# A change to a kernel

A Trainium2 kernel in raw Bass for eight cores. Each change is traced through the code before it is run; then its result is given, and at the end why.

## The inputs

From the reference program:

~~~python
kernel_name = 'mk_recurrent_d1_jaxref_1024_8783a4'
~~~

The reference program's inputs, by name, type and shape, before any split over the cores:

~~~text
L0_attn_x: float32 [8, 4096, 1024]
L0_attn_decay_logit: float32 [1024]
L0_attn_W: float32 [1024, 1024]
L0_attn_b: float32 [1024]
L0_attn_conv_w: float32 [1024, 1, 5]
L0_attn_conv_b: float32 [1024]
L0_ffn_cn_w1: float32 [1024, 1024]
L0_ffn_cn_b1: float32 [1024]
L0_ffn_cn_w2: float32 [1024, 512]
L0_ffn_cn_b2: float32 [512]
L0_ffn_cn_w3: float32 [512, 256]
L0_ffn_cn_b3: float32 [256]
L0_ffn_cn_w4: float32 [256, 1]
L0_ffn_cn_b4: float32 [1]
L0_ffn_gc_w1: float32 [1024, 512]
L0_ffn_gc_b1: float32 [512]
L0_ffn_gc_w2: float32 [512, 256]
L0_ffn_gc_b2: float32 [256]
L0_ffn_gc_w3: float32 [256, 1]
L0_ffn_gc_b3: float32 [1]
L0_ffn_adaptive_range: float32 [1]
~~~

## The kernel

This version passes the check below.

~~~python
import numpy as np
from contextlib import ExitStack
import concourse.bass as bass
import concourse.mybir as mybir
from concourse.bass_utils import run_bass_kernel_spmd
F32 = mybir.dt.float32
BF16 = mybir.dt.bfloat16
AF = mybir.ActivationFunctionType
ALU = mybir.AluOpType
AX = mybir.AxisListType
P = 128
D = 1024
NCH = D // P
T = 4096
TT = 256
NT = T // TT
NB = T // P
EPS = 1e-5
N_CORES = 8
GROUPS = [(0,), (1,), (2, 3), (4, 5), (6, 7), (8, 9), (10, 11), (12, 13), (14,), (15,)]
def group_of(i):
    return [i in g for g in GROUPS].index(True)
SV_DL = 0
SV_BATT = 8
SV_CONVB = 16
SV_B1 = 24
SV_B2 = 32
SV_B3 = 36
SV_GB1 = 38
SV_GB2 = 42
SV_CW = 44
SV_W4 = 84
SV_G3 = 86
SV = 88
def build_nc():
    nc = bass.Bass("TRN2", target_bir_lowering=False)
    xt = nc.dram_tensor("x_t", [NT, P, NCH * TT], F32, kind="ExternalInput").ap()
    xr_h = nc.dram_tensor("x_n", [NT, P, 2 * D], F32, kind="ExternalInput").ap()
    wts_h = nc.dram_tensor("w_ret_t", [4, P, 2 * D], F32, kind="ExternalInput").ap()
    w1_h = nc.dram_tensor("cn_w1", [P, NCH, D], F32, kind="ExternalInput").ap()
    w2_h = nc.dram_tensor("cn_w2", [P, NCH, 512], F32, kind="ExternalInput").ap()
    w3_h = nc.dram_tensor("cn_w3", [P, 4, 256], F32, kind="ExternalInput").ap()
    g1_h = nc.dram_tensor("gc_w1", [P, NCH, 512], F32, kind="ExternalInput").ap()
    g2_h = nc.dram_tensor("gc_w2", [P, 4, 256], F32, kind="ExternalInput").ap()
    sv_h = nc.dram_tensor("svec", [P, SV], F32, kind="ExternalInput").ap()
    sr_h = nc.dram_tensor("srow", [1, 4], F32, kind="ExternalInput").ap()
    yt = nc.dram_tensor("y_t", [NT, P, NCH * TT], F32, kind="ExternalOutput").ap()
    scr = nc.dram_tensor("scr_stats", [NB * 2 * P], F32, kind="Internal").ap()
    uses = [0] * 8
    slot = {}
    held = [None] * 8
    def place(key, bank):
        slot[key] = (bank, uses[bank], held[bank])
        uses[bank] += 1
        held[bank] = key
    held[6] = ("z", 0)
    held[7] = ("z", 1)
    place(("mr", 0), 4)
    place(("mr", 1), 5)
    for j in range(4):
        place(("u", 0, j), (2 * j) % 6)
        place(("v", 0, j), (2 * j + 1) % 6)
    place(("l2", 0, 0, 0), 2)
    place(("l2", 0, 0, 1), 3)
    place(("l3", 0, 0), 4)
    place(("l4", 0, 0), 5)
    for d in range(4):
        place(("a", 0, d), d)
    place("gz", 4)
    place("g1", 5)
    place("g2", 6)
    place("g3", 7)
    for k in range(NT):
        if k > 0:
            place(("a", k, 0), 0)
            place(("a", k, 1), 1)
            place(("a", k, 2), 5)
            place(("a", k, 3), 6)
        place(("l2", k, 1, 0), 2)
        place(("l2", k, 1, 1), 3)
        place(("l3", k, 1), 4)
        place(("l4", k, 1), 7)
        if k + 1 < NT:
            for j in range(4):
                place(("u", k + 1, j), 2 * j)
                place(("v", k + 1, j), 2 * j + 1)
        place(("l2", k, 2, 0), 0)
        place(("l2", k, 2, 1), 1)
        if k + 1 < NT:
            place(("l2", k + 1, 0, 0), 2)
            place(("l2", k + 1, 0, 1), 3)
        place(("l3", k, 2), 4)
        if k + 1 < NT:
            place(("l3", k + 1, 0), 5)
        place(("l4", k, 2), 6)
        if k + 1 < NT:
            place(("l4", k + 1, 0), 7)
    with ExitStack() as ctx:
        e_ = ctx.enter_context
        def sb(name, shape, dt):
            return e_(nc.sbuf_tensor(name, shape, dt))
        def sem(name):
            return e_(nc.semaphore(name))
        wtsb = sb("wtsb", [P, NCH, D], BF16)
        w1b = sb("w1b", [P, NCH, D], BF16)
        w1n = sb("w1n", [P, 4, D], BF16)
        w2b = sb("w2b", [P, NCH, 512], BF16)
        w3b = sb("w3b", [P, 4, 256], BF16)
        w4b = sb("w4b", [P, 2, P], BF16)
        gw2b = sb("gw2b", [P, 4, 256], BF16)
        gw3b = sb("gw3b", [P, 2, P], BF16)
        diag = sb("diag", [P, 40, P], BF16)
        svec = sb("svec_s", [P, SV], F32)
        srb = sb("srb", [P, 4], F32)
        a_t = sb("a_t", [P, NCH], F32)
        a_s = sb("a_s", [P, NCH], F32)
        oma = sb("oma", [P, NCH], F32)
        bsum = sb("bsum", [P, NCH], F32)
        half_b = sb("half_b", [P, 2], F32)
        c0col = sb("c0col", [P, 1], F32)
        c1col = sb("c1col", [P, 1], F32)
        tgf = sb("tgf", [P, 2], F32)
        carry = sb("carry", [P, NCH], F32)
        ones_f = sb("ones_f", [P, P], F32)
        gcvb = sb("gcvb", [P, NCH], BF16)
        gch1b = sb("gch1b", [P, 4], BF16)
        gch2b = sb("gch2b", [P, 2], BF16)
        bnst = sb("bnst", [P, 4, 2, 6], F32)
        sd = sb("sd", [P, NB], F32)
        stat = sb("stat", [P, NB, 2], F32)
        mrT = [sb(f"mrT{i}", [P, 32], F32) for i in range(2)]
        rm = sb("rm", [P, NB], F32)
        rmsum = sb("rmsum", [P, 1], F32)
        MR = sb("MR", [P, 512], F32)
        xn = [sb(f"xn{i}", [P, NCH * TT], F32) for i in range(3)]
        xnb = [sb(f"xnb{i}", [P, NCH, TT + 4], BF16) for i in range(2)]
        scanb = sb("scanb", [P, NCH, TT], F32)
        svb = sb("svb", [P, NCH, TT], BF16)
        Us = sb("Us", [P, NCH, TT], F32)
        Vs = sb("Vs", [P, NCH, TT], F32)
        h1 = [sb(f"h1_{i}", [P, NCH, TT], BF16) for i in range(2)]
        h2 = [sb(f"h2_{i}", [P, 4, TT], BF16) for i in range(2)]
        h3 = [sb(f"h3_{i}", [P, 2, TT], BF16) for i in range(2)]
        pre = sb("pre", [P, 4, 2, TT], F32)
        tk = [sb(f"tk{i}", [P, TT], F32) for i in range(3)]
        kt = [sb(f"kt{i}", [P, TT], F32) for i in range(2)]
        al2 = sb("al2", [P, TT], F32)
        be2 = sb("be2", [P, TT], F32)
        al3 = sb("al3", [P, TT], F32)
        be3 = sb("be3", [P, TT], F32)
        sv_ = [sb(f"sret{i}", [P, NCH * TT], F32) for i in range(2)]
        Zb = sb("Zb", [P, NCH * TT], F32)
        Gb = sb("Gb", [P, NCH * TT], F32)
        xr = [sb(f"xr{i}", [P, NCH * TT], F32) for i in range(2)]
        pb = [e_(nc.psum_tensor(f"pb{i}", [P, 512], F32)) for i in range(8)]
        gw1b = pre[:].rearrange("p a b t -> p (a b t)").bitcast(BF16).rearrange("p (c m) -> p c m", c=NCH)
        ring = [xr[0], xr[1], Zb, Gb, xn[2]]
        z_row = scanb[0:1].rearrange("p c t -> p (c t)")
        spread = scanb[:].rearrange("p c t -> p (c t)")
        ident = Us[:, 0, 0:P]
        def ct(t):
            return t[:].rearrange("p (c t) -> p c t", c=NCH)
        def bl(t):
            return t[:].rearrange("p (b f) -> p b f", b=2)
        s_small = sem("s_small")
        s_w1 = sem("s_w1")
        s_w2 = sem("s_w2")
        s_w3 = sem("s_w3")
        s_g1 = sem("s_g1")
        s_g2 = sem("s_g2")
        s_wst = [sem(f"s_wst{i}") for i in range(2)]
        s_rl = [sem(f"s_rl{i}") for i in range(5)]
        s_x = [sem(f"s_x{i}") for i in range(3)]
        s_mr = sem("s_mr")
        s_scr = sem("s_scr")
        s_xr = [sem(f"s_xr{i}") for i in range(2)]
        s_out = [sem(f"s_out{i}") for i in range(2)]
        s_full = [sem(f"s_full{i}") for i in range(8)]
        s_at = sem("s_at")
        s_set = sem("s_set")
        s_diag = sem("s_diag")
        s_wc = sem("s_wc")
        s_w1n = sem("s_w1n")
        s_id = sem("s_id")
        s_ag = sem("s_ag")
        s_ve = sem("s_ve")
        s_sq = sem("s_sq")
        s_r = sem("s_r")
        s_mrT = sem("s_mrT")
        s_spread = sem("s_spread")
        s_z = sem("s_z")
        s_bn = sem("s_bn")
        s_gd = sem("s_gd")
        s_ga = sem("s_ga")
        s_ln1 = sem("s_ln1")
        s_xn = sem("s_xn")
        s_cast = sem("s_cast")
        s_halo = sem("s_halo")
        s_scan = sem("s_scan")
        s_car = sem("s_car")
        s_sv = sem("s_sv")
        s_ku = sem("s_ku")
        s_uv = sem("s_uv")
        s_h1 = [sem(f"s_h1_{i}") for i in range(3)]
        s_h2 = [sem(f"s_h2_{i}") for i in range(3)]
        s_h3 = [sem(f"s_h3_{i}") for i in range(3)]
        s_tk = [sem(f"s_tk{i}") for i in range(3)]
        s_kd = sem("s_kd")
        s_pm = sem("s_pm")
        s_pre = sem("s_pre")
        s_ev = sem("s_ev")
        s_zm = sem("s_zm")
        s_out3 = sem("s_out3")
        s_tg = sem("s_tg")
        s_f2 = sem("s_f2")
        s_fin = sem("s_fin")
        block = e_(nc.Block())
        def emptied(key):
            if key == "gz":
                return s_gd, 2
            if key in ("g1", "g2", "g3"):
                return s_ga, int(key[1])
            kind, k = key[0], key[1]
            if kind == "z":
                return s_gd, 1
            if kind == "mr":
                return s_xn, k + 1
            if kind == "u":
                return s_ku, 4 * k + key[2] + 1
            if kind == "v":
                return s_uv, 4 * k + key[2] + 1
            if kind == "l2":
                return s_h2[key[2]], 4 * k + 2 * key[3] + 2
            if kind == "l3":
                return s_h3[key[2]], 2 * k + 2
            if kind == "l4":
                return s_tk[key[2]], k + 1
            return s_ev, 4 * k + key[2] + 1
        @block.sync
        def _(sync):
            sync.dma_start(out=svec[:], in_=sv_h).then_inc(s_small, 16)
            sync.dma_start(out=srb[:], in_=sr_h.broadcast_to([P, 4])).then_inc(s_small, 16)
            def ring_load(i):
                if i >= 5:
                    sync.wait_ge(s_z, i - 4)
                sync.dma_start(out=ring[i % 5][:], in_=xr_h[i]).then_inc(s_rl[i % 5], 16)
            def x_load(k):
                sync.dma_start(out=xn[k % 3][:], in_=xt[k]).then_inc(s_x[k % 3], 16)
            def w_load(i):
                if i >= 2:
                    sync.wait_ge(s_wc, i - 1)
                sync.dma_start(out=sv_[i % 2][:], in_=wts_h[i]).then_inc(s_wst[i % 2], 16)
            def mr_load(k):
                if k >= 3:
                    sync.wait_ge(s_xn, k)
                sync.wait_ge(s_scr, 128)
                sync.dma_start(out=MR[:], in_=scr[k * 512:(k + 1) * 512].partition_broadcast(P)).then_inc(s_mr, 16)
            ring_load(0)
            x_load(0)
            ring_load(1)
            ring_load(2)
            x_load(1)
            ring_load(3)
            ring_load(4)
            w_load(0)
            w_load(1)
            for i in range(5, 10):
                ring_load(i)
            w_load(2)
            ring_load(10)
            ring_load(11)
            w_load(3)
            for i in range(12, NT):
                ring_load(i)
            for h in range(2):
                sync.wait_ge(s_mrT, h + 1)
                dst = scr[h * 4096:(h + 1) * 4096].rearrange("(j i q) -> i j q", i=4, q=32)
                for i in range(4):
                    sync.dma_start(out=dst[i], in_=mrT[h][32 * i:32 * i + 32, :]).then_inc(s_scr, 16)
            for k in range(NT + 1):
                if k + 2 < NT:
                    if k == 0:
                        sync.wait_ge(s_z, 15)
                    else:
                        sync.wait_ge(s_out3, k)
                    x_load(k + 2)
                    mr_load(k + 2)
                if k < NT:
                    if k < 2:
                        sync.wait_ge(s_z, NT)
                    else:
                        sync.wait_ge(s_out[k % 2], 16 * (k // 2))
                    sync.dma_start(out=xr[k % 2][:], in_=xt[k]).then_inc(s_xr[k % 2], 16)
                if k >= 1:
                    sync.wait_ge(s_fin, k)
                    sync.dma_start(out=yt[k - 1], in_=xr[(k - 1) % 2][:]).then_inc(s_out[(k - 1) % 2], 16)
            sync.wait_ge(s_out[0], 16 * (NT // 2))
            sync.wait_ge(s_out[1], 16 * (NT // 2))
        @block.gpsimd
        def _(pool):
            pool.dma_start(out=w1b[:], in_=w1_h).then_inc(s_w1, 16)
            pool.memset(ident, 1.0).then_inc(s_id, 1)
            pool.wait_ge(s_id, 1)
            pool.affine_select(out=ident, in_=ident, pattern=[[1, P]], compare_op=ALU.is_equal, fill=0.0,
                               base=0, channel_multiplier=-1).then_inc(s_id, 1)
            pool.wait_ge(s_small, 32)
            for i in range(40):
                d = pool.affine_select(
                    out=diag[:, i, :],
                    in_=svec[:, SV_CW + i:SV_CW + i + 1].broadcast_to([P, P]),
                    pattern=[[1, P]], compare_op=ALU.is_equal, fill=0.0,
                    base=0, channel_multiplier=-1)
            d.then_inc(s_diag, 1)
            def halo(k):
                if k + 1 < NT:
                    pool.wait_ge(s_xn, k + 2)
                    pool.tensor_copy(out=xnb[k % 2][:, :, TT + 2:TT + 4], in_=ct(xn[(k + 1) % 3])[:, :, 0:2])
                    if k >= 1:
                        pool.wait_ge(s_ev, 4 * k)
                    pool.tensor_copy(out=xnb[(k + 1) % 2][:, :, 0:2],
                                     in_=ct(xn[k % 3])[:, :, TT - 2:TT]).then_inc(s_halo, 1)
                else:
                    pool.wait_ge(s_ev, 4 * (k - 1))
                    pool.memset(xnb[k % 2][:, :, TT + 2:TT + 4], 0.0).then_inc(s_halo, 1)
            pool.memset(xnb[0][:, :, 0:2], 0.0)
            pool.wait_ge(s_r, 2)
            pool.dma_start(out=w2b[:], in_=w2_h).then_inc(s_w2, 16)
            pool.dma_start(out=w3b[:], in_=w3_h).then_inc(s_w3, 16)
            halo(0)
            pool.wait_ge(s_r, 4)
            pool.dma_start(out=gw1b, in_=g1_h).then_inc(s_g1, 16)
            pool.dma_start(out=gw2b[:], in_=g2_h).then_inc(s_g2, 16)
            for k in range(1, NT):
                halo(k)
        @block.scalar
        def _(act):
            act.wait_ge(s_small, 32)
            act.activation(out=a_t[:], in_=svec[:, SV_DL:SV_DL + 8], func=AF.Tanh, scale=0.5).then_inc(s_at, 1)
            def filled(key):
                b, before, _ = slot[key]
                act.wait_ge(s_full[b], before + 1)
                return pb[b]
            def root(g):
                a, b = 2 * GROUPS[g][0], 2 * GROUPS[g][-1] + 2
                act.wait_ge(s_ve, g + 1)
                act.activation(out=sd[:, a:b], in_=sd[:, a:b], func=AF.Sqrt).then_inc(s_sq, 1)
            def cast_x(k):
                act.wait_ge(s_xn, k + 1)
                act.activation(out=xnb[k % 2][:, :, 2:TT + 2], in_=ct(xn[k % 3]), func=AF.Copy).then_inc(s_cast, 1)
            def cast_scan(k):
                act.wait_ge(s_scan, k + 1)
                act.activation(out=svb[:], in_=scanb[:], func=AF.Copy).then_inc(s_sv, 1)
            def gelu_u(k, j):
                bank = filled(("u", k, j))
                for m in (0, 1):
                    act.activation(out=h1[1][:, 2 * j + m, :], in_=bank[:, m * TT:(m + 1) * TT], func=AF.Gelu,
                                   bias=svec[:, SV_B1 + 2 * j + m:SV_B1 + 2 * j + m + 1]).then_inc(s_h1[0], 1)
            def keep_uv(k, j):
                bank = filled(("u", k, j))
                if k >= 1:
                    act.wait_ge(s_pre, 8 * (k - 1) + 4 + j + 1)
                act.activation(out=Us[:, 2 * j:2 * j + 2, :], in_=bank[:].rearrange("p (c t) -> p c t", c=2),
                               func=AF.Copy).then_inc(s_ku, 1)
                bank = filled(("v", k, j))
                act.activation(out=Vs[:, 2 * j:2 * j + 2, :], in_=bank[:].rearrange("p (c t) -> p c t", c=2),
                               func=AF.Copy).then_inc(s_uv, 1)
            def gelu_pre(k, c, j):
                n = 8 * k + 4 * (c - 1) + j
                act.wait_ge(s_pre, n + 1)
                for m in (0, 1):
                    act.activation(out=h1[0][:, 2 * j + m, :], in_=pre[:, n % 4, m, :], func=AF.Gelu,
                                   bias=svec[:, SV_B1 + 2 * j + m:SV_B1 + 2 * j + m + 1]).then_inc(s_h1[c], 1)
            def gelu2(k, c, d):
                bank = filled(("l2", k, c, d))
                for m in (0, 1):
                    e = 2 * d + m
                    act.activation(out=h2[c == 0][:, e, :], in_=bank[:, m * TT:(m + 1) * TT], func=AF.Gelu,
                                   bias=svec[:, SV_B2 + e:SV_B2 + e + 1]).then_inc(s_h2[c], 1)
            def gelu3(k, c):
                bank = filled(("l3", k, c))
                for m in (0, 1):
                    act.activation(out=h3[c == 0][:, m, :], in_=bank[:, m * TT:(m + 1) * TT], func=AF.Gelu,
                                   bias=svec[:, SV_B3 + m:SV_B3 + m + 1]).then_inc(s_h3[c], 1)
            def tanh_k(k, c):
                bank = filled(("l4", k, c))
                act.activation(out=tk[c][:], in_=bank[:, 0:TT], func=AF.Tanh, scale=0.5,
                               bias=half_b[:, 0:1]).then_inc(s_tk[c], 1)
            def evict(k, d):
                bank = filled(("a", k, d))
                if d == 0 and k >= 2:
                    act.wait_ge(s_fin, k - 1)
                for m in (0, 1):
                    e = 2 * d + m
                    a = act.activation(out=ct(sv_[k % 2])[:, e, :], in_=bank[:, m * TT:(m + 1) * TT],
                                       func=AF.Identity, bias=bsum[:, e:e + 1])
                a.then_inc(s_ev, 1)
            def tanh_out(k):
                act.wait_ge(s_out3, k + 1)
                if k >= 1:
                    act.wait_ge(s_fin, k)
                act.activation(out=Gb[:], in_=Zb[:], func=AF.Silu).then_inc(s_tg, 1)
            act.wait_ge(s_set, 1)
            root(0)
            root(1)
            cast_x(0)
            root(2)
            for j in range(4):
                gelu_u(0, j)
                keep_uv(0, j)
                if j == 1:
                    root(3)
            root(4)
            cast_x(1)
            cast_scan(0)
            gelu2(0, 0, 0)
            gelu2(0, 0, 1)
            gelu3(0, 0)
            tanh_k(0, 0)
            for g in range(5, 10):
                root(g)
            evict(0, 0)
            evict(0, 1)
            bank = filled("g1")
            for m in range(4):
                a = act.activation(out=gch1b[:, m:m + 1], in_=bank[:, m:m + 1], func=AF.Gelu,
                                   bias=svec[:, SV_GB1 + m:SV_GB1 + m + 1])
            a.then_inc(s_ga, 1)
            evict(0, 2)
            bank = filled("g2")
            for m in range(2):
                a = act.activation(out=gch2b[:, m:m + 1], in_=bank[:, m:m + 1], func=AF.Gelu,
                                   bias=svec[:, SV_GB2 + m:SV_GB2 + m + 1])
            a.then_inc(s_ga, 1)
            evict(0, 3)
            bank = filled("g3")
            act.activation(out=tgf[:, 0:1], in_=bank[:, 0:1], func=AF.Tanh, scale=0.5,
                           bias=half_b[:, 1:2]).then_inc(s_ga, 1)
            for k in range(NT):
                gelu_pre(k, 1, 0)
                if k >= 1:
                    evict(k, 0)
                gelu_pre(k, 1, 1)
                if k >= 1:
                    evict(k, 1)
                gelu_pre(k, 1, 2)
                gelu_pre(k, 1, 3)
                if k >= 1:
                    evict(k, 2)
                    if k + 1 < NT:
                        cast_x(k + 1)
                gelu2(k, 1, 0)
                gelu2(k, 1, 1)
                gelu3(k, 1)
                if k >= 1:
                    evict(k, 3)
                tanh_k(k, 1)
                if k >= 1:
                    tanh_out(k - 1)
                for j in range(4):
                    if k + 1 < NT:
                        gelu_u(k + 1, j)
                    gelu_pre(k, 2, j)
                    if k + 1 < NT:
                        keep_uv(k + 1, j)
                if k + 1 < NT:
                    cast_scan(k + 1)
                gelu2(k, 2, 0)
                gelu2(k, 2, 1)
                if k + 1 < NT:
                    gelu2(k + 1, 0, 0)
                    gelu2(k + 1, 0, 1)
                gelu3(k, 2)
                if k + 1 < NT:
                    gelu3(k + 1, 0)
                tanh_k(k, 2)
                if k + 1 < NT:
                    tanh_k(k + 1, 0)
            tanh_out(NT - 1)
        @block.vector
        def _(dve):
            dve.wait_ge(s_at, 1)
            dve.tensor_scalar(out=a_s[:], in0=a_t[:], scalar1=0.5, scalar2=0.5, op0=ALU.mult, op1=ALU.add)
            dve.tensor_scalar(out=oma[:], in0=a_t[:], scalar1=-0.5, scalar2=0.5, op0=ALU.mult, op1=ALU.add)
            dve.wait_ge(s_small, 32)
            dve.scalar_tensor_tensor(out=bsum[:], in0=svec[:, SV_BATT:SV_BATT + 8], scalar=1.0,
                                     in1=svec[:, SV_CONVB:SV_CONVB + 8], op0=ALU.mult, op1=ALU.add)
            dve.tensor_scalar(out=half_b[:], in0=srb[:, 0:2], scalar1=0.5, scalar2=None, op0=ALU.mult)
            for cc in range(2):
                dve.tensor_copy(out=w4b[:, cc, :], in_=svec[:, SV_W4 + cc:SV_W4 + cc + 1].broadcast_to([P, P]))
                dve.tensor_copy(out=gw3b[:, cc, :], in_=svec[:, SV_G3 + cc:SV_G3 + cc + 1].broadcast_to([P, P]))
            dve.memset(ones_f[:], 1.0)
            dve.memset(carry[:], 0.0).then_inc(s_set, 1)
            dve.wait_ge(s_set, 1)
            def stats(g):
                for i in GROUPS[g]:
                    dve.wait_ge(s_rl[i % 5], 16 * (i // 5 + 1))
                    for b in range(2):
                        for h in range(2):
                            n = dve.bn_stats(out=bnst[:, 2 * (i % 2) + b, h, :],
                                             in_=bl(ring[i % 5])[:, b, h * 512:(h + 1) * 512])
                n.then_inc(s_bn, 1)
                dve.wait_ge(s_bn, g + 1)
                for i in GROUPS[g]:
                    for b in range(2):
                        n = dve.bn_aggr(out=stat[:, 2 * i + b, :], in_=bnst[:, 2 * (i % 2) + b, :, :])
                n.then_inc(s_ag, 1)
                dve.wait_ge(s_ag, g + 1)
                a, b = 2 * GROUPS[g][0], 2 * GROUPS[g][-1] + 2
                dve.tensor_scalar(out=sd[:, a:b], in0=stat[:, a:b, 1], scalar1=float(EPS),
                                  scalar2=None, op0=ALU.add).then_inc(s_ve, 1)
            def inverse(g):
                a, b = 2 * GROUPS[g][0], 2 * GROUPS[g][-1] + 2
                dve.wait_ge(s_sq, g + 1)
                dve.reciprocal(out=stat[:, a:b, 1], in_=sd[:, a:b]).then_inc(s_r, 1)
            def turn(h):
                dve.wait_ge(s_r, group_of(8 * h + 7) + 1)
                dve.transpose(out=mrT[h][:],
                              in_=stat[:, 16 * h:16 * h + 16, :].rearrange("p b s -> p (b s)")).then_inc(s_mrT, 1)
            def spread_out(k):
                dve.wait_ge(s_id, 2)
                dve.wait_ge(s_r, group_of(k) + 1)
                for b in range(2):
                    for s in range(2):
                        n = 4 * k + 2 * b + s
                        i = dve.tensor_scalar(out=spread[:, n * P:(n + 1) * P], in0=ident,
                                              scalar1=stat[:, 2 * k + b, s:s + 1], scalar2=None, op0=ALU.mult)
                i.then_inc(s_spread, 1)
            def normalise(k):
                x4 = xn[k % 3][:].rearrange("p (c b q) -> p c b q", c=NCH, b=2)
                if k < 2:
                    dve.wait_ge(s_full[4 + k], slot[("mr", k)][1] + 1)
                    mr4 = pb[4 + k][:].rearrange("p (b s q) -> p b s q", b=2, s=2)
                else:
                    dve.wait_ge(s_mr, 16 * (k - 1))
                    mr4 = MR[:].rearrange("p (b s q) -> p b s q", b=2, s=2)
                dve.wait_ge(s_x[k % 3], 16 * (k // 3 + 1))
                dve.tensor_sub(out=x4, in0=x4,
                               in1=mr4[:, :, 0, :].unsqueeze(1).broadcast_to([P, NCH, 2, P])).then_inc(s_ln1, 1)
                dve.wait_ge(s_ln1, k + 1)
                dve.tensor_mul(out=x4, in0=x4,
                               in1=mr4[:, :, 1, :].unsqueeze(1).broadcast_to([P, NCH, 2, P])).then_inc(s_xn, 1)
            def scan(k):
                dve.wait_ge(s_xn, max(k + 1, 2))
                if k >= 1:
                    dve.wait_ge(s_sv, k)
                    dve.wait_ge(s_car, k)
                for c in range(NCH):
                    s = dve.tensor_tensor_scan(
                        out=scanb[:, c, :], data0=a_s[:, c:c + 1].broadcast_to([P, TT]),
                        data1=ct(xn[k % 3])[:, c, :], initial=carry[:, c:c + 1], op0=ALU.mult, op1=ALU.add)
                s.then_inc(s_scan, 1)
                dve.wait_ge(s_scan, k + 1)
                dve.tensor_copy(out=carry[:], in_=scanb[:, :, TT - 1]).then_inc(s_car, 1)
            def scale_w(i):
                dve.wait_ge(s_wst[i % 2], 16 * (i // 2 + 1))
                for b in range(2):
                    c = 2 * i + b
                    w = dve.tensor_scalar(out=wtsb[:, c, :], in0=bl(sv_[i % 2])[:, b, :],
                                          scalar1=oma[:, c:c + 1], scalar2=None, op0=ALU.mult)
                w.then_inc(s_wc, 1)
            n_kd = [0]
            def settle(inst):
                inst.then_inc(s_kd, 1)
                n_kd[0] += 1
                dve.wait_ge(s_kd, n_kd[0])
            def pair(t):
                return t[:].unsqueeze(1).broadcast_to([P, 2, TT])
            def whole(t):
                return t[:].unsqueeze(1).broadcast_to([P, NCH, TT])
            def coupling(c):
                return dve.tensor_scalar(out=tk[c][:], in0=tk[c][:], scalar1=c1col[:], scalar2=c0col[:],
                                         op0=ALU.mult, op1=ALU.add)
            def cycle1(k):
                dve.wait_ge(s_tk[0], k + 1)
                settle(coupling(0))
                def mul(j):
                    n = 8 * k + j
                    dve.wait_ge(s_uv, 4 * k + j + 1)
                    if k >= 1:
                        dve.wait_ge(s_h1[2], 8 * (k - 1) + 2 * j + 2)
                    dve.tensor_mul(out=pre[:, n % 4, :, :], in0=pair(tk[0]),
                                   in1=Vs[:, 2 * j:2 * j + 2, :]).then_inc(s_pm, 1)
                def add(j):
                    n = 8 * k + j
                    dve.wait_ge(s_pm, n + 1)
                    dve.tensor_add(out=pre[:, n % 4, :, :], in0=pre[:, n % 4, :, :],
                                   in1=Us[:, 2 * j:2 * j + 2, :]).then_inc(s_pre, 1)
                mul(0)
                for j in range(4):
                    if j + 1 < 4:
                        mul(j + 1)
                    add(j)
            def cycle2(k):
                dve.wait_ge(s_tk[1], k + 1)
                settle(coupling(1))
                dve.tensor_add(out=be2[:], in0=tk[0][:], in1=tk[1][:])
                settle(dve.tensor_mul(out=kt[0][:], in0=tk[0][:], in1=tk[1][:]))
                settle(dve.tensor_scalar(out=al2[:], in0=kt[0][:], scalar1=-1.0, scalar2=1.0,
                                         op0=ALU.mult, op1=ALU.add))
                def mul(j):
                    n = 8 * k + 4 + j
                    dve.wait_ge(s_h1[1], 8 * k + 2 * j + 2)
                    dve.tensor_mul(out=pre[:, n % 4, :, :], in0=pair(al2), in1=Us[:, 2 * j:2 * j + 2, :])
                    dve.tensor_mul(out=Vs[:, 2 * j:2 * j + 2, :], in0=pair(be2),
                                   in1=Vs[:, 2 * j:2 * j + 2, :]).then_inc(s_pm, 1)
                def add(j):
                    n = 8 * k + 4 + j
                    dve.wait_ge(s_pm, n + 1)
                    dve.tensor_add(out=pre[:, n % 4, :, :], in0=pre[:, n % 4, :, :],
                                   in1=Vs[:, 2 * j:2 * j + 2, :]).then_inc(s_pre, 1)
                mul(0)
                for j in range(4):
                    if j + 1 < 4:
                        mul(j + 1)
                    add(j)
            def rotate(k):
                x = xn[k % 3]
                dve.wait_ge(s_tk[2], k + 1)
                settle(coupling(2))
                dve.tensor_mul(out=kt[0][:], in0=tk[2][:], in1=be2[:])
                settle(dve.tensor_mul(out=kt[1][:], in0=tk[2][:], in1=al2[:]))
                dve.tensor_sub(out=al3[:], in0=al2[:], in1=kt[0][:])
                settle(dve.tensor_add(out=be3[:], in0=be2[:], in1=kt[1][:]))
                dve.tensor_mul(out=ct(Zb), in0=whole(al3), in1=ct(x))
                dve.wait_ge(s_halo, k + 1)
                dve.wait_ge(s_cast, k + 1)
                dve.tensor_mul(out=ct(x), in0=whole(be3), in1=ct(x)).then_inc(s_zm, 1)
                dve.wait_ge(s_zm, k + 1)
                dve.tensor_add(out=ct(Zb)[:, 0:2, :], in0=ct(Zb)[:, 0:2, :], in1=ct(x)[:, 4:6, :])
                dve.tensor_sub(out=ct(Zb)[:, 2:4, :], in0=ct(Zb)[:, 2:4, :], in1=ct(x)[:, 6:8, :])
                dve.tensor_sub(out=ct(Zb)[:, 4:6, :], in0=ct(Zb)[:, 4:6, :], in1=ct(x)[:, 0:2, :])
                dve.tensor_add(out=ct(Zb)[:, 6:8, :], in0=ct(Zb)[:, 6:8, :],
                               in1=ct(x)[:, 2:4, :]).then_inc(s_out3, 1)
            def finish(k):
                dve.wait_ge(s_tg, k + 1)
                dve.wait_ge(s_ev, 4 * k + 4)
                dve.tensor_mul(out=Gb[:], in0=Gb[:], in1=sv_[k % 2][:]).then_inc(s_f2, 1)
                dve.wait_ge(s_f2, k + 1)
                dve.wait_ge(s_xr[k % 2], 16 * (k // 2 + 1))
                dve.tensor_add(out=xr[k % 2][:], in0=Gb[:], in1=xr[k % 2][:]).then_inc(s_fin, 1)
            stats(0)
            inverse(0)
            spread_out(0)
            stats(1)
            inverse(1)
            spread_out(1)
            normalise(0)
            dve.wait_ge(s_w1, 16)
            dve.tensor_scalar(out=w1n[:], in0=w1b[:, 2:6, :], scalar1=-1.0, scalar2=None,
                              op0=ALU.mult).then_inc(s_w1n, 1)
            stats(2)
            inverse(2)
            normalise(1)
            scan(0)
            stats(3)
            inverse(3)
            scale_w(0)
            scale_w(1)
            stats(4)
            inverse(4)
            turn(0)
            stats(5)
            inverse(5)
            scale_w(2)
            stats(6)
            inverse(6)
            scale_w(3)
            for g in range(7, 10):
                stats(g)
                inverse(g)
            turn(1)
            dve.wait_ge(s_r, len(GROUPS))
            settle(dve.tensor_mul(out=rm[:], in0=stat[:, :, 0], in1=stat[:, :, 1]))
            dve.reduce_sum(out=rmsum[:], in_=rm[:], axis=AX.X)
            dve.wait_ge(s_sv, 1)
            dve.wait_ge(s_car, 1)
            dve.wait_ge(s_z, NT)
            for h in range(2):
                i = dve.tensor_copy(out=z_row[:, h * 512:(h + 1) * 512], in_=pb[6 + h][0:1, :])
            i.then_inc(s_gd, 1)
            dve.wait_ge(s_full[4], slot["gz"][1] + 1)
            dve.tensor_scalar(out=gcvb[:], in0=pb[4][:, 0:8], scalar1=pb[4][:, 8:9], scalar2=float(1.0 / T),
                              op0=ALU.subtract, op1=ALU.mult).then_inc(s_gd, 1)
            dve.wait_ge(s_ga, 3)
            settle(dve.tensor_mul(out=tgf[:, 1:2], in0=tgf[:, 0:1], in1=srb[:, 2:3]))
            dve.tensor_scalar(out=c0col[:], in0=tgf[:, 1:2], scalar1=0.7, scalar2=0.1, op0=ALU.mult, op1=ALU.add)
            settle(dve.tensor_scalar(out=c1col[:], in0=srb[:, 2:3], scalar1=0.3, scalar2=None, op0=ALU.mult))
            for k in range(NT):
                cycle1(k)
                if k >= 1:
                    rotate(k - 1)
                cycle2(k)
                if k + 1 < NT:
                    scan(k + 1)
                if k + 2 < NT:
                    normalise(k + 2)
                if k >= 1:
                    finish(k - 1)
            rotate(NT - 1)
            finish(NT - 1)
        @block.tensor
        def _(pe):
            def empty(key):
                b, _, before = slot[key]
                if before is not None:
                    pe.wait_ge(*emptied(before))
                return pb[b], s_full[b]
            def z_sum(i):
                pe.wait_ge(s_r, group_of(i) + 1)
                for b in range(2):
                    for h in range(2):
                        n = 2 * i + b
                        m = pe.matmul(out=pb[6 + h][0:1, :], lhsT=stat[:, n, 1:2],
                                      rhs=bl(ring[i % 5])[:, b, h * 512:(h + 1) * 512],
                                      start=(n == 0), stop=(n == NB - 1))
                m.then_inc(s_z, 1)
            def spread_rows(k):
                bank, full = empty(("mr", k))
                pe.wait_ge(s_spread, k + 1)
                for n in range(4):
                    i = pe.matmul(out=bank[:, n * P:(n + 1) * P], lhsT=ones_f[:],
                                  rhs=spread[:, (4 * k + n) * P:(4 * k + n + 1) * P], start=True, stop=True)
                i.then_inc(full, 1)
            def u_net(k, j):
                bank, full = empty(("u", k, j))
                x = xnb[k % 2]
                for m in (0, 1):
                    e = slice((2 * j + m) * P, (2 * j + m + 1) * P)
                    for cc in range(NCH):
                        i = pe.matmul(out=bank[:, m * TT:(m + 1) * TT], lhsT=w1b[:, cc, e],
                                      rhs=x[:, cc, 2:TT + 2], start=(cc == 0), stop=(cc == NCH - 1))
                i.then_inc(full, 1)
            def v_net(k, j):
                bank, full = empty(("v", k, j))
                x = xnb[k % 2]
                for m in (0, 1):
                    e = slice((2 * j + m) * P, (2 * j + m + 1) * P)
                    parts = [(w1b[:, 0, e], 4), (w1b[:, 1, e], 5), (w1n[:, 0, e], 6), (w1n[:, 1, e], 7),
                             (w1n[:, 2, e], 0), (w1n[:, 3, e], 1), (w1b[:, 6, e], 2), (w1b[:, 7, e], 3)]
                    for n, (w, cc) in enumerate(parts):
                        i = pe.matmul(out=bank[:, m * TT:(m + 1) * TT], lhsT=w, rhs=x[:, cc, 2:TT + 2],
                                      start=(n == 0), stop=(n == NCH - 1))
                i.then_inc(full, 1)
            def layer2(k, c):
                for d in range(2):
                    bank, full = empty(("l2", k, c, d))
                    for m in (0, 1):
                        e = 2 * d + m
                        for cc in range(NCH):
                            if e == 0 and cc % 2 == 0:
                                pe.wait_ge(s_h1[c], 8 * k + cc + 2)
                            i = pe.matmul(out=bank[:, m * TT:(m + 1) * TT], lhsT=w2b[:, cc, e * P:(e + 1) * P],
                                          rhs=h1[c == 0][:, cc, :], start=(cc == 0), stop=(cc == NCH - 1))
                    i.then_inc(full, 1)
            def layer3(k, c):
                bank, full = empty(("l3", k, c))
                for m in (0, 1):
                    for cc in range(4):
                        if m == 0 and cc % 2 == 0:
                            pe.wait_ge(s_h2[c], 4 * k + cc + 2)
                        i = pe.matmul(out=bank[:, m * TT:(m + 1) * TT], lhsT=w3b[:, cc, m * P:(m + 1) * P],
                                      rhs=h2[c == 0][:, cc, :], start=(cc == 0), stop=(cc == 3))
                i.then_inc(full, 1)
            def layer4(k, c):
                bank, full = empty(("l4", k, c))
                for cc in range(2):
                    pe.wait_ge(s_h3[c], 2 * k + cc + 1)
                    i = pe.matmul(out=bank[:, 0:TT], lhsT=w4b[:, cc, :], rhs=h3[c == 0][:, cc, :],
                                  start=(cc == 0), stop=(cc == 1))
                i.then_inc(full, 1)
            def attention(k, e):
                key = ("a", k, e // 2)
                bank, full = empty(key) if e % 2 == 0 else (pb[slot[key][0]], s_full[slot[key][0]])
                if e == 0:
                    pe.wait_ge(s_sv, k + 1)
                    pe.wait_ge(s_halo, k + 1)
                o = bank[:, (e % 2) * TT:(e % 2 + 1) * TT]
                for c in range(NCH):
                    pe.matmul(out=o, lhsT=wtsb[:, c, e * P:(e + 1) * P], rhs=svb[:, c, :],
                              start=(c == 0), stop=False)
                for t in range(5):
                    i = pe.matmul(out=o, lhsT=diag[:, e * 5 + t, :], rhs=xnb[k % 2][:, e, t:t + TT],
                                  start=False, stop=(t == 4))
                if e % 2 == 1:
                    i.then_inc(full, 1)
            pe.wait_ge(s_set, 1)
            spread_rows(0)
            z_sum(0)
            spread_rows(1)
            z_sum(1)
            z_sum(2)
            pe.wait_ge(s_w1, 16)
            pe.wait_ge(s_w1n, 1)
            pe.wait_ge(s_cast, 1)
            u_net(0, 0)
            v_net(0, 0)
            u_net(0, 1)
            v_net(0, 1)
            z_sum(3)
            u_net(0, 2)
            v_net(0, 2)
            u_net(0, 3)
            v_net(0, 3)
            for i in range(4, 7):
                z_sum(i)
            pe.wait_ge(s_w2, 16)
            layer2(0, 0)
            pe.wait_ge(s_w3, 16)
            layer3(0, 0)
            layer4(0, 0)
            for i in range(7, 12):
                z_sum(i)
            pe.wait_ge(s_wc, 4)
            pe.wait_ge(s_diag, 1)
            attention(0, 0)
            attention(0, 1)
            z_sum(12)
            z_sum(13)
            attention(0, 2)
            attention(0, 3)
            for i in range(14, NT):
                z_sum(i)
            bank, full = empty("gz")
            pe.wait_ge(s_gd, 1)
            for c in range(NCH):
                pe.matmul(out=bank[:, c:c + 1], lhsT=z_row[:, c * P:(c + 1) * P], rhs=ones_f[0:1, 0:1],
                          start=True, stop=True)
            pe.matmul(out=bank[:, 8:9], lhsT=ones_f[:], rhs=rmsum[:], start=True, stop=True).then_inc(full, 1)
            attention(0, 4)
            attention(0, 5)
            bank, full = empty("g1")
            pe.wait_ge(s_gd, 2)
            pe.wait_ge(s_g1, 16)
            for m in range(4):
                for c in range(NCH):
                    i = pe.matmul(out=bank[:, m:m + 1], lhsT=gw1b[:, c, m * P:(m + 1) * P],
                                  rhs=gcvb[:, c:c + 1], start=(c == 0), stop=(c == NCH - 1))
            i.then_inc(full, 1)
            attention(0, 6)
            bank, full = empty("g2")
            pe.wait_ge(s_ga, 1)
            pe.wait_ge(s_g2, 16)
            for m in range(2):
                for c in range(4):
                    i = pe.matmul(out=bank[:, m:m + 1], lhsT=gw2b[:, c, m * P:(m + 1) * P],
                                  rhs=gch1b[:, c:c + 1], start=(c == 0), stop=(c == 3))
            i.then_inc(full, 1)
            attention(0, 7)
            bank, full = empty("g3")
            pe.wait_ge(s_ga, 2)
            for c in range(2):
                i = pe.matmul(out=bank[:, 0:1], lhsT=gw3b[:, c, :], rhs=gch2b[:, c:c + 1],
                              start=(c == 0), stop=(c == 1))
            i.then_inc(full, 1)
            for k in range(NT):
                if k >= 1:
                    for e in range(6):
                        attention(k, e)
                layer2(k, 1)
                if k >= 1:
                    attention(k, 6)
                layer3(k, 1)
                if k >= 1:
                    attention(k, 7)
                layer4(k, 1)
                if k + 1 < NT:
                    pe.wait_ge(s_cast, k + 2)
                    for j in range(4):
                        u_net(k + 1, j)
                        v_net(k + 1, j)
                layer2(k, 2)
                if k + 1 < NT:
                    layer2(k + 1, 0)
                layer3(k, 2)
                if k + 1 < NT:
                    layer3(k + 1, 0)
                layer4(k, 2)
                if k + 1 < NT:
                    layer4(k + 1, 0)
    return nc
def kernel(**inputs):
    x = np.asarray(inputs["L0_attn_x"], dtype=np.float32)
    W = np.asarray(inputs["L0_attn_W"], dtype=np.float32)
    svec = np.zeros((P, SV), dtype=np.float32)
    def col_layout(v, nch):
        return np.ascontiguousarray(np.asarray(v, dtype=np.float32).reshape(nch, P).T)
    svec[:, SV_DL:SV_DL + 8] = col_layout(inputs["L0_attn_decay_logit"], 8)
    svec[:, SV_BATT:SV_BATT + 8] = col_layout(inputs["L0_attn_b"], 8)
    svec[:, SV_CONVB:SV_CONVB + 8] = col_layout(inputs["L0_attn_conv_b"], 8)
    svec[:, SV_B1:SV_B1 + 8] = col_layout(inputs["L0_ffn_cn_b1"], 8)
    svec[:, SV_B2:SV_B2 + 4] = col_layout(inputs["L0_ffn_cn_b2"], 4)
    svec[:, SV_B3:SV_B3 + 2] = col_layout(inputs["L0_ffn_cn_b3"], 2)
    svec[:, SV_GB1:SV_GB1 + 4] = col_layout(inputs["L0_ffn_gc_b1"], 4)
    svec[:, SV_GB2:SV_GB2 + 2] = col_layout(inputs["L0_ffn_gc_b2"], 2)
    cw = np.asarray(inputs["L0_attn_conv_w"], np.float32).reshape(D, 5)
    svec[:, SV_CW:SV_CW + 40] = cw.reshape(NCH, P, 5).transpose(1, 0, 2).reshape(P, 40)
    svec[:, SV_W4:SV_W4 + 2] = col_layout(inputs["L0_ffn_cn_w4"], 2)
    svec[:, SV_G3:SV_G3 + 2] = col_layout(inputs["L0_ffn_gc_w3"], 2)
    srow = np.zeros((1, 4), dtype=np.float32)
    srow[0, 0] = np.asarray(inputs["L0_ffn_cn_b4"], np.float32).reshape(())
    srow[0, 1] = np.asarray(inputs["L0_ffn_gc_b3"], np.float32).reshape(())
    srow[0, 2] = np.asarray(inputs["L0_ffn_adaptive_range"], np.float32).reshape(())
    def w_layout(w, nch):
        w = np.asarray(w, np.float32)
        return np.ascontiguousarray(w.reshape(nch, P, w.shape[1]).transpose(1, 0, 2))
    common = {
        "w_ret_t": np.ascontiguousarray(
            W.T.reshape(4, 2, P, D).transpose(0, 2, 1, 3).reshape(4, P, 2 * D)),
        "cn_w1": w_layout(inputs["L0_ffn_cn_w1"], NCH),
        "cn_w2": w_layout(inputs["L0_ffn_cn_w2"], NCH),
        "cn_w3": w_layout(inputs["L0_ffn_cn_w3"], 4),
        "gc_w1": w_layout(inputs["L0_ffn_gc_w1"], NCH),
        "gc_w2": w_layout(inputs["L0_ffn_gc_w2"], 4),
        "svec": svec,
        "srow": srow,
    }
    in_maps = []
    for b in range(N_CORES):
        m = dict(common)
        m["x_t"] = np.ascontiguousarray(
            x[b].T.reshape(NCH, P, NT, TT).transpose(2, 1, 0, 3).reshape(NT, P, NCH * TT))
        m["x_n"] = np.ascontiguousarray(
            x[b].reshape(NT, 2, P, D).transpose(0, 2, 1, 3).reshape(NT, P, 2 * D))
        in_maps.append(m)
    nc = build_nc()
    res = run_bass_kernel_spmd(nc, in_maps, core_ids=list(range(N_CORES)))
    outs = []
    for r in res.results:
        yt = np.asarray(r["y_t"]).reshape(NT, P, NCH, TT).transpose(2, 1, 0, 3)
        outs.append(yt.reshape(D, T).T)
    out = np.stack(outs, axis=0)
    return np.ascontiguousarray(out).astype(np.float32)
~~~

## The check

Each version is built for the chip and then run in the instruction-level simulator with its race detector on. The run must end, and the outputs must be finite and agree with the reference within bounds. A version can fail by a data race, a semaphore race, a deadlock, NaN or inf, wrong values, a read of memory that it has not written, or a refusal by the build. The simulator fills memory that was never written with NaN and refuses most reads of bytes that still belong to an earlier tile.

## Change 1, to the kernel above

~~~diff
--- before.py
+++ after.py
@@ -195,10 +195,12 @@
         s_ln1 = sem("s_ln1")
         s_xn = sem("s_xn")
         s_cast = sem("s_cast")
+        s_castd = sem("s_castd")
         s_halo = sem("s_halo")
         s_scan = sem("s_scan")
         s_car = sem("s_car")
         s_sv = sem("s_sv")
+        s_svd = sem("s_svd")
         s_ku = sem("s_ku")
         s_uv = sem("s_uv")
         s_h1 = [sem(f"s_h1_{i}") for i in range(3)]
@@ -215,6 +217,10 @@
         s_f2 = sem("s_f2")
         s_fin = sem("s_fin")
         block = e_(nc.Block())
+        def cast_done(k):
+            return (s_cast, k + 1) if k < 2 else (s_castd, 16 * (k - 1))
+        def scan_cast_done(k):
+            return (s_sv, 1) if k == 0 else (s_svd, 16 * k)
         def emptied(key):
             if key == "gz":
                 return s_gd, 2
@@ -330,8 +336,20 @@
             pool.wait_ge(s_r, 4)
             pool.dma_start(out=gw1b, in_=g1_h).then_inc(s_g1, 16)
             pool.dma_start(out=gw2b[:], in_=g2_h).then_inc(s_g2, 16)
-            for k in range(1, NT):
-                halo(k)
+            def cast_x(k):
+                pool.wait_ge(s_xn, k + 1)
+                pool.wait_ge(s_ev, 4 * (k - 1))
+                pool.dma_start(out=xnb[k % 2][:, :, 2:TT + 2], in_=ct(xn[k % 3])).then_inc(s_castd, 16)
+            def cast_scan(k):
+                pool.wait_ge(s_scan, k + 1)
+                pool.wait_ge(s_ev, 4 * k)
+                pool.dma_start(out=svb[:], in_=scanb[:]).then_inc(s_svd, 16)
+            for k in range(NT):
+                if 2 <= k + 1 < NT:
+                    cast_x(k + 1)
+                if k + 1 < NT:
+                    cast_scan(k + 1)
+                    halo(k + 1)
         @block.scalar
         def _(act):
             act.wait_ge(s_small, 32)
@@ -446,8 +464,6 @@
                 gelu_pre(k, 1, 3)
                 if k >= 1:
                     evict(k, 2)
-                    if k + 1 < NT:
-                        cast_x(k + 1)
                 gelu2(k, 1, 0)
                 gelu2(k, 1, 1)
                 gelu3(k, 1)
@@ -462,8 +478,6 @@
                     gelu_pre(k, 2, j)
                     if k + 1 < NT:
                         keep_uv(k + 1, j)
-                if k + 1 < NT:
-                    cast_scan(k + 1)
                 gelu2(k, 2, 0)
                 gelu2(k, 2, 1)
                 if k + 1 < NT:
@@ -542,7 +556,7 @@
             def scan(k):
                 dve.wait_ge(s_xn, max(k + 1, 2))
                 if k >= 1:
-                    dve.wait_ge(s_sv, k)
+                    dve.wait_ge(*scan_cast_done(k - 1))
                     dve.wait_ge(s_car, k)
                 for c in range(NCH):
                     s = dve.tensor_tensor_scan(
@@ -623,7 +637,7 @@
                 settle(dve.tensor_add(out=be3[:], in0=be2[:], in1=kt[1][:]))
                 dve.tensor_mul(out=ct(Zb), in0=whole(al3), in1=ct(x))
                 dve.wait_ge(s_halo, k + 1)
-                dve.wait_ge(s_cast, k + 1)
+                dve.wait_ge(*cast_done(k))
                 dve.tensor_mul(out=ct(x), in0=whole(be3), in1=ct(x)).then_inc(s_zm, 1)
                 dve.wait_ge(s_zm, k + 1)
                 dve.tensor_add(out=ct(Zb)[:, 0:2, :], in0=ct(Zb)[:, 0:2, :], in1=ct(x)[:, 4:6, :])
@@ -672,7 +686,7 @@
             dve.wait_ge(s_r, len(GROUPS))
             settle(dve.tensor_mul(out=rm[:], in0=stat[:, :, 0], in1=stat[:, :, 1]))
             dve.reduce_sum(out=rmsum[:], in_=rm[:], axis=AX.X)
-            dve.wait_ge(s_sv, 1)
+            dve.wait_ge(*scan_cast_done(0))
             dve.wait_ge(s_car, 1)
             dve.wait_ge(s_z, NT)
             for h in range(2):
@@ -772,7 +786,7 @@
                 key = ("a", k, e // 2)
                 bank, full = empty(key) if e % 2 == 0 else (pb[slot[key][0]], s_full[slot[key][0]])
                 if e == 0:
-                    pe.wait_ge(s_sv, k + 1)
+                    pe.wait_ge(*scan_cast_done(k))
                     pe.wait_ge(s_halo, k + 1)
                 o = bank[:, (e % 2) * TT:(e % 2 + 1) * TT]
                 for c in range(NCH):
@@ -791,7 +805,7 @@
             z_sum(2)
             pe.wait_ge(s_w1, 16)
             pe.wait_ge(s_w1n, 1)
-            pe.wait_ge(s_cast, 1)
+            pe.wait_ge(*cast_done(0))
             u_net(0, 0)
             v_net(0, 0)
             u_net(0, 1)
@@ -864,7 +878,7 @@
                     attention(k, 7)
                 layer4(k, 1)
                 if k + 1 < NT:
-                    pe.wait_ge(s_cast, k + 2)
+                    pe.wait_ge(*cast_done(k + 1))
                     for j in range(4):
                         u_net(k + 1, j)
                         v_net(k + 1, j)
~~~

### Trace

1. Hunks in order.
 - `s_castd` and `s_svd` are added.
 - `cast_done(k)` maps k<2 to `(s_cast, k+1)` and otherwise to `(s_castd, 16*(k-1))`. `scan_cast_done(k)` maps 0 to `(s_sv, 1)` and otherwise to `(s_svd, 16*k)`.
 - The Pool loop is rewritten: `cast_x` (DMA xn to xnb), `cast_scan` (DMA scanb to svb), then `halo(k + 1)`.
 - The ACT loop loses `cast_x(k + 1)` and `cast_scan(k + 1)`.
 - `scan`, `rotate` and the z_row prologue on DVE, and `attention`, `u_net(0,0)` and the loop on PE, wait on the new pairs.

2. Is the new DMA legal? It casts F32 to BF16, SBUF to SBUF, from the Pool queue. The Trainium skill ties cast during DMA to SWDGE on GpSimd, so the issuing engine is right. Shapes: `xnb[k % 2][:, :, 2:TT + 2]` is [128, 8, 256] with chunk step 260, and `ct(xn[k % 3])` is [128, 8, 256]. The partition is dim 0 on both sides. The start is 4 bytes into the row, aligned for bf16. `svb` and `scanb` are both whole [128, 8, 256]. No SBUF space is added, and two more semaphores are.

3. Remaining ACT casts: `cast_x(0)`, `cast_x(1)`, `cast_scan(0)`. They leave s_cast at 2 and s_sv at 1. `cast_done(0)`=(s_cast,1), `cast_done(1)`=(s_cast,2), `scan_cast_done(0)`=(s_sv,1). These targets are reached.

4. Pool trips.
 - k=0: no `cast_x`; `cast_scan(1)` waits s_scan>=2 and s_ev>=4; `halo(1)` waits s_xn>=3 and s_ev>=4.
 - k=1: `cast_x(2)` waits s_xn>=3 and s_ev>=4; `cast_scan(2)` waits s_scan>=3 and s_ev>=8; `halo(2)` waits s_xn>=4 and s_ev>=8.
 - k=2: `cast_x(3)` waits s_xn>=4 and s_ev>=8.
 - k=14: `cast_x(15)`, `cast_scan(15)`, then `halo(15)` with its memset.
 - k=15: nothing.
 Totals: s_castd 14*16=224=`cast_done(15)`; s_svd 15*16=240=`scan_cast_done(15)`.

5. Can this order deadlock? `cast_scan(1)` needs `scan(1)`, which DVE issues after `cycle2(0)`, and `evict(0,3)`, which ACT issues before its loop. `halo(1)` needs `normalise(2)`, right after `scan(1)`. PE needs `cast_done(1)` from ACT for `u_net(1)`, then `scan_cast_done(1)` and s_halo 2 for `attention(1,0)`. Then `cast_x(2)` has its counts, and PE wants it only after `layer4(1,1)`.
 Middle trip k=7: `cast_x(8)` needs s_xn 9 (`normalise(8)`, DVE trip 6) and s_ev 28 (`evict(6,3)`, ACT trip 6). PE wants it in trip 7. `cast_scan(8)` needs `scan(8)`, DVE trip 7 after `cycle2(7)`, whose `tk[1]` follows `evict(7,3)`, so s_ev 32 is consistent. `rotate(7)` in DVE trip 8 needs s_halo 8, from Pool trip 6. No cycle appears.

6. Are the overwritten buffers free? `cast_x(k)` writes xnb[k%2], last read by `attention(k-2)`. s_ev>=4(k-1) counts `evict(k-2,3)`, and `u_net(k-2)` and `v_net(k-2)` precede that attention on PE. `cast_scan(k)` writes svb after s_ev>=4k, so `attention(k-1)` is finished. Both waits cover the readers.

7. Do the halo columns meet the DMA? `halo(k)` writes columns 258:260 of xnb[k%2] and 0:2 of xnb[(k+1)%2]. The DMA writes 2:258. The bytes are disjoint, and here these two engines need no order.

8. Sources: `cast_x(k)` reads xn[k%3], overwritten by `rotate(k)`, which waits `cast_done(k)`. `cast_scan(k)` reads scanb, overwritten by `scan(k+1)`, which waits `scan_cast_done(k)`. The protection exists provided each value identifies its own DMA, which is the next question.

9. Can two DMAs on s_svd be in flight together? `cast_scan(k+1)` waits s_scan>=k+2, thus `scan(k+1)`, which begins with `dve.wait_ge(*scan_cast_done(k))`. So `cast_scan(k)` has landed before the next is issued. For k=1: `cast_scan(2)` needs `scan(2)`, which waited s_svd>=16. One at a time; s_svd is sound.

10. Can two DMAs on s_castd be in flight together? Take `cast_x(2)` and `cast_x(3)`. Pool does not wait on s_castd anywhere. Between the two, Pool waits s_scan>=3, s_ev>=8 and s_xn>=4, and the question is whether any of these implies that `cast_x(2)` landed.
 - s_ev 8 is `evict(1,3)`, in ACT trip 1 before `tanh_k(1,1)`. It needs `attention(1,7)`, which PE issues before `layer4(1,1)` and so before `pe.wait_ge(*cast_done(k + 1))` with k=1.
 - s_scan 3 is `scan(2)` in DVE trip 1. It waits s_xn>=3, `scan_cast_done(1)` (s_svd 16) and s_car 2. No s_castd.
 - s_xn 4 is `normalise(3)`, DVE trip 1, after `scan(2)`. It waits s_mr and s_x. The load behind it waits s_out3>=1, from `rotate(0)`, whose cast wait is (s_cast,1).

11. Could `cycle2(1)`, ahead of `scan(2)`, pull in `u_net(2)`? Its waits are s_tk[1]>=2 and s_h1[1]>=8+2j+2. The latter is from `gelu_pre(1,1,j)`, which ACT issues before `gelu_u(2,0)`. `cycle2` fills all four `pre` slots with only those waits; none depends on `gelu_pre(1,2,j)`, which sits behind `gelu_u(2,j)`. `rotate(0)` waits only for tile 0's cast. So no path leads from `cast_x(2)`'s completion to `cast_x(3)`'s issue.

12. Does the shared Pool queue order them? The Trainium skill's DMA page says completion is not in order on a queue, and that each of 16 engines posts its own +1. It names this case: with two in flight on one semaphore, a wait for the first can pass on the second's early increments. Here PE's s_castd>=16 for tile 2 may be met by, say, 12 from `cast_x(2)` and 4 from `cast_x(3)`. `u_net(2)` could then read unfinished xnb[0]. `rotate(2)` has the same target, although it runs after PE work that depends on that tile.

13. Does it recur? For every k from 2 to 14, `cast_x(k+1)` needs s_xn>=k+2 and s_ev>=4k, both reachable before PE passes `cast_done(k)`. The other DMA semaphores contrast with this: s_x, s_rl and s_xr are split per slot, and `mr_load` waits `s_xn` before reuse.

14. Weighing: casts, counts, buffer reuse and progress hold up. The fault is s_castd, incremented by successive unordered DMAs while intermediate values are awaited. It is a semaphore race on the ordering itself, whatever the timing; a data race on xnb would only follow from it. The forecast is that the detector reports a semaphore race on s_castd. The remaining doubt is whether it credits same-queue DMAs with an order.

Verdict before the run: it fails with a semaphore race (chance of passing: 17 in 100).

### Result

The version failed with a semaphore race.

~~~text
SemaphoreRace: Pool (I-304) increments semaphore 149:s_castd from 16 to 32 and is not ordered after PE (I-4770)'s wait for it >= 16, which can be met by Pool (I-294) (incremented it to 16) and also by this update: on hardware the wait may pass after either.
~~~

## Trying a fix

Steps 10 and 12 found it: Pool I-294 is `cast_x(2)`, raising s_castd to 16, I-304 is `cast_x(3)`, raising it to 32, and PE I-4770 is the tile 2 wait for 16. The repair must place each cast after its predecessor's landing.

~~~diff
--- before.py
+++ after.py
@@ -338,4 +338,5 @@
             pool.dma_start(out=gw2b[:], in_=g2_h).then_inc(s_g2, 16)
             def cast_x(k):
+                pool.wait_ge(*cast_done(k - 1))
                 pool.wait_ge(s_xn, k + 1)
                 pool.wait_ge(s_ev, 4 * (k - 1))
~~~

From `cast_x(3)` on, Pool waits for 16*(k-2) before issuing, so each increment follows all those that PE's and DVE's earlier targets count. For `cast_x(2)` the wait is s_cast>=2, met by ACT's prologue. Every later wait concerns a DMA already issued, whose own conditions are met, so no cycle arises. Step 9's ordering covers s_svd. The remaining risk is a second race hidden in the moved casts, though their source and destination guards appear complete. Chance of passing: 90 in 100.

The patched version passed the check.

In that run the detector reported no race, and the added Pool wait brought no deadlock; the patched version was not run on a chip. The patch cures the fault and keeps every moved cast on its DMA. It gives up the overlap of consecutive `cast_x` DMAs and holds Pool's later `cast_scan` and `halo` work behind the landing. A semaphore per `xnb` slot, as `s_x` has per `xn` slot, is another place to mend: `cast_x(k + 2)` waits for `evict(k, 3)`, which follows PE's wait for `cast_x(k)`. The try's sentence that the repair must place each cast after its predecessor's landing is therefore too strict.

## Why change 1 failed

The rule comes from the Trainium skill's DMA page: a wait on a semaphore shared by two DMAs in flight can pass on a mixture of their engine increments, and a common queue gives no completion order. Before the change ACT, a strict FIFO, raised `s_cast` by one per completed cast. By the same page a chip could be harmed too, with `u_net(2, 0)` reading an unfinished `xnb[0]`; not run.

The trace in hindsight. Step 10 decided it by asking which Pool wait implies that `cast_x(2)` landed, and steps 11 and 12 closed the indirect path and the queue. Two details are false. Step 9 says that `scan` begins with the cast wait; its `s_xn` wait comes first, but both precede the scan instructions, so the order holds. Step 11 says `cycle2` fills the `pre` slots "with only those waits"; it also waits on `s_kd` through `settle` and on `s_pm` in `add`. Both are raised by DVE itself, so the conclusion stands.

The failing run settles the doubt of step 14: the detector does not take the shared Pool queue as ordering the second DMA's increment after the first DMA's completion. Step 9's approval of `s_svd` fits the patched version, which passes with that semaphore unchanged. The runs showed no second fault.

To carry over. When casts move from an in-order engine to DMAs counted on one semaphore, check for each awaited intermediate value that the next DMA's issue is ordered behind the earlier one's landing or its wait. Waits that only free the buffers may not give that order.
